# A change to a kernel

A Trainium2 kernel in raw Bass. Each change is traced through the code before it is run; then its result is given, and at the end why.

## The inputs

The reference program's inputs, by name, type and shape:

~~~text
x: float32 [3125, 64]
src: int32 [100000]
dst: int32 [100000]
edge_attr_32: float32 [100000, 32]
L1_gnn_We: float32 [32, 64]
L1_gnn_be: float32 [64]
L1_gnn_W1: float32 [64, 64]
L1_gnn_b1: float32 [64]
L1_gnn_gamma: float32 [64]
L1_gnn_beta: float32 [64]
L1_gnn_W2: float32 [64, 64]
L1_gnn_b2: float32 [64]
L2_gnn_W: float32 [64, 64]
L2_gnn_b: float32 [64]
L2_gnn_Wr: float32 [64, 64]
L2_gnn_br: float32 [64]
L3_gnn_W: float32 [64, 256]
L3_gnn_att_src: float32 [1, 4, 64]
L3_gnn_att_dst: float32 [1, 4, 64]
L3_gnn_bias: float32 [64]
~~~

## The kernel

This version passes the check below. Parts that the changes do not touch are left out, as marked.

~~~python
from contextlib import ExitStack
import concourse.bass as bass
from concourse import mybir
ALU = mybir.AluOpType
ACT = mybir.ActivationFunctionType
AX = mybir.AxisListType.X
F32 = mybir.dt.float32
F16 = mybir.dt.float16
BF16 = mybir.dt.bfloat16
I32 = mybir.dt.int32
P = 128
LO = 2048.0
class Count:
    def __init__(self, eng, sem):
        self.eng, self.sem, self.n, self.base = eng, sem, 0, 0
    def add(self, ins):
        ins.then_inc(self.sem, 1)
        self.n += 1
        return ins
    def here(self):
        self.eng.wait_ge(self.sem, self.base + self.n)
    def loop(self, i, per):
        self.base, self.n0, self.per = i * per, self.n, per
    def end(self, times):
        assert self.n - self.n0 == self.per, (self.n - self.n0, self.per)
        self.base, self.n = 0, self.n0 + self.per * times
def gnn_kernel(nc, x, dst, edges, We, be, W1, b1, gamma, beta, W2, b2, Wl, bl, Wr, br, Wg, att_s, att_d, bias_g, out):
    N, D = x.shape
    E = dst.shape[0]
    DE = edges.shape[1] - 2
    T = -(-N // P)
    W = 13
    K = 4
    WG = 11
    G = 22
    SLOT = P * K
    NW = W * WG * G
    ROW = 160
    R = E // ROW
    NC = WG * K
    KEY = T * W
    EC = DE + 2
    H = att_s.shape[1]
    TP = T * P
    BL = [(t, min(4, T - t)) for t in range(0, T, 4)]
    NB = len(BL)
    HOPS = 10
    EPS = 1e-5
    LAST = N - (T - 1) * P
    XS = 256.0
    S1 = D + 1
    RB = 6
    NG = 5
    NT = T // NG
    BANKS = ((0, 3, 2, 4, 5), (1, 0, 3, 2, 4), (5, 1, 0, 3, 2), (4, 5, 1, 0, 2), (3, 4, 5, 1, 2))
    EARLY = 15
    SEED = float(0x5F3759DF)
    RING = 3
    SLOTS = 2
    PART = ((0, 0, 6), (1, 2, 6), (1, 6, 13), (2, 5, 13), (3, 9, 13))
    NODES = ((0, 6), (2, 13), (5, 13), (9, 13))
    WIDE = [(T * (b_ - a_) + 1) // 2 * 2 for a_, b_ in NODES]
    OK = [sum(WIDE[:k]) for k in range(K + 1)]
    UNITS = ((0, 3), (3, 6), (6, 9), (9, WG))
    U = 3
    NU = len(UNITS)
    GE = 125
    GC = E // GE
    BIG = 3e38
    GS = H * D + H
    WIDEST = 16.0
    STEEP = 2.0 ** 40
    MOST = 2048.0
    with ExitStack() as ctx:
        def sb(name, shape, dt):
            return ctx.enter_context(nc.sbuf_tensor(name, shape, dt))
        def ps(name, shape, dt=F32):
            return ctx.enter_context(nc.psum_tensor(name, shape, dt))
        def sem(name):
            return ctx.enter_context(nc.semaphore(name))
        starts_d = nc.dram_tensor("starts_d", (256,), I32)
        C = sb("C", [P, T, TP], F16)
# ... lines 83 to 109 left out
        with ExitStack() as built:
            def bb(name, shape, dt):
                return built.enter_context(nc.sbuf_tensor(name, shape, dt))
            iota_p = bb("iota_p", [P, P], F16)
            iota_key = bb("iota_key", [P, OK[K]], F16)
            iota_j = bb("iota_j", [P, W, 2], F16)
            iota_t = bb("iota_t", [P, T, 2], F16)
            woff = bb("woff", [P, WG, K], F32)
            with ExitStack() as search:
                def tb(name, shape, dt):
                    return search.enter_context(nc.sbuf_tensor(name, shape, dt))
# ... lines 121 to 126 left out
                st_i = tb("st_i", [P, 2], I32)
            raw = bb("raw", [P, 2, WG, K, EC], I32)
            ohp = bb("ohp", [P, SLOTS * U, K, P], F16)
            ohk = bb("ohk", [P, SLOTS * U, OK[K]], F16)
            ohj = bb("ohj", [P, 2, W, NC], F16)
            oht = bb("oht", [P, 2, T, NC], F16)
            eahl = bb("eahl", [P, NC, 2 * DE + 1], F16)
            ki = bb("ki", [P, 2, WG, K], I32)
            key2 = bb("key2", [P, 2, WG, K, 2], F16)
            pl2 = bb("pl2", [P, 2, WG, K, 2], F16)
            dl16 = bb("dl16", [P, WG, K], F16)
            kt1 = bb("kt1", [P, WG, K], F16)
            tv16 = bb("tv16", [P, WG, K], F16)
        xs = sb("xs", [P, T, D], F32)
        with ExitStack() as layers:
            def lb(name, shape, dt):
                return layers.enter_context(nc.sbuf_tensor(name, shape, dt))
            GH = lb("GH", [P, 2, T, 2 * D], F16)
            plo = lb("plo", [P, 2, 4, D], F32)
            S = lb("S", [P, 2, 4, D], F32)
            V = lb("V", [P, 2, 4, D], F32)
# ... lines 148 to 152 left out
        F = sb("F", [P, T, 4 * S1], F16)
        FN = sb("FN", [P, T, 2 * S1], F16)
# ... lines 155 to 183 left out
        def gb(n, dt):
            a = place[0]
            place[0] += n * (1 if dt == F16 else 2)
            place[0] += place[0] % 2
            v_ = Cs[:, a:a + n * (1 if dt == F16 else 2)]
            return v_ if dt == F16 else v_.bitcast(dt)
# ... lines 190 to 217 left out
        gh_d = nc.dram_tensor("gh_d", (TP, 2 * D), F16).ap()
        ts_d = nc.dram_tensor("ts_d", (TP, GS), F32).ap()
        td_d = nc.dram_tensor("td_d", (TP, 2 * H), F32).ap()
# ... lines 221 to 234 left out
        s_rows = sem("s_rows")
        s_start = sem("s_start")
        s_startd = sem("s_startd")
        s_startrow = sem("s_startrow")
        s_raw = [sem(f"s_raw{i}") for i in range(2)]
        s_ki = sem("s_ki")
        s_kt = sem("s_kt")
        s_pl = sem("s_pl")
        s_ohj = sem("s_ohj")
        s_oht = sem("s_oht")
        s_oh = sem("s_oh")
        s_deg = sem("s_deg")
        s_ohused = sem("s_ohused")
        s_evict = sem("s_evict")
        s_chk = sem("s_chk")
        s_chks = sem("s_chks")
        s_wsq = sem("s_wsq")
        s_flag = sem("s_flag")
        s_wsqs = sem("s_wsqs")
# ... lines 254 to 260 left out
        AGO = WG
        HALVES = ((0, 6), (6, WG))
        def back(w):
            return RING if w >= RING else max(k for k in range(WG) if k % RING == w) * -1 + WG + w
        def attrs(par, w0, w1_):
            return raw[:, par].bitcast(F32).rearrange("p w k c -> p (w k) c")[:, w0 * K:w1_ * K, 2:]
        def by_act(h, b, t):
            return t % 10 != 8 if h == H - 1 or b in (0, NG - 1) else t % 5 != 3
        def steps(h, b, t):
            return sum(by_act(h_, b_, t_) for h_ in range(H) for b_ in range(NG) for t_ in range(T) if (h_, b_, t_) <= (h, b, t))
        def pairs_of(t0):
            return F[:, t0:t0 + NT, :].rearrange("p t (e l c) -> p (t e) l c", e=2, l=2)
        def unit(h, b, t):
            return (h * NG + b) * T + t
        TURN = {}
# ... lines 276 to 279 left out
        def before(h, b, j):
            mine = TURN[h, b, j]
            same = [n_ for (h_, b_, j_), n_ in TURN.items() if BANKS[b_][j_] == BANKS[b][j] and n_ < mine]
            return max(same) + 1 if same else 0
        def gathered(kk, i=None):
            return (g_gath[2 + (kk - 8) // 4], (kk - 8) % 4) if i is None else (g_gath[kk], i)
# ... lines 286 to 372 left out
        s_degacc = sem("s_degacc")
        s_hi = sem("s_hi")
        s_dif = sem("s_dif")
        s_lo = sem("s_lo")
        s_v = sem("s_v")
        s_g = sem("s_g")
# ... lines 379 to 381 left out
        def _(sp):
# ... lines 383 to 387 left out
            sp.wait_ge(s_startrow, 16)
            def load_half(g, par, half):
                w0, w1_ = HALVES[half]
                _, begins = nc.values_load_multi_w_load_instructions(
                    starts_row[0:1, bass.ds(g * WG + w0, w1_ - w0)], engines=[mybir.EngineType.SP], min_val=0, max_val=E,
                    skip_runtime_bounds_check_because="the starts are counts, and were held to E on the chip, and SLOT edges to no node follow the last one")
                for w, s in enumerate(begins):
                    sp.dma_start(raw[:, par, w0 + w], edges[bass.ds(s, SLOT), :].rearrange("(k p) c -> p k c", p=P)).then_inc(s_raw[par], 16)
            for g in range(2):
                for half in range(2):
                    load_half(g, g, half)
            with sp.Fori(0, G // 2 - 1) as i:
                for par in range(2):
                    g = i * 2 + (2 + par)
                    for half in range(2):
                        sp.wait_ge(s_lo, i * (2 * NU) + (par * NU + 2 * half + 2))
                        load_half(g, par, half)
            sp.wait_ge(s_degacc, 1)
            sp.wait_ge(s_eaev, G)
            sp.wait_ge(s_xpad, 1)
            sp.dma_start(xs[:, 0:T - 1, :], x[0:(T - 1) * P, :].rearrange("(t p) d -> p t d", p=P)).then_inc(s_x, 16)
            sp.dma_start(xs[0:LAST, T - 1, :], x[(T - 1) * P:N, :]).then_inc(s_x, 16)
            for e, a_ in enumerate((att_s, att_d)):
                sp.dma_start(att[:, e], a_.to_broadcast([P, H, D])).then_inc(s_x, 16)
            sp.wait_ge(s_flag, 1)
            dense = sp.value_load(flag[0:1, 0:1], min_val=0, max_val=1)
            def chunks(scan):
                with sp.Fori(0, GC) as ch:
                    sp.wait_ge(g_done, scan * GC + (ch + 1))
                    sp.dma_start(g_raw[0:GE, :], edges[bass.ds(ch * GE, GE), :]).then_inc(g_load, 16)
# ... lines 418 to 420 left out
            def general_hop(kk, par):
                with sp.If(dense == 0):
                    sp.wait_ge(s_gh, kk * NB + NB)
                    sp.dma_start(gh_d.rearrange("(t p) c -> p t c", p=P), GH[:, par]).then_inc(g_tab, 16)
                    sp.wait_ge(g_tab, kk * 16 + 16)
                    sp.sem_inc(g_pad, 1)
                    chunks(kk + 1)
# ... lines 428 to 458 left out
        def _(pool):
# ... lines 460 to 472 left out
            for k in range(K):
                pool.iota(iota_key[:, OK[k]:OK[k + 1]], pattern=[[1, WIDE[k]]], base=T * NODES[k][0], channel_multiplier=0, allow_small_or_imprecise_dtypes=True).then_inc(s_iota, 1)
            pool.iota(iota_j[:], pattern=[[1, W], [0, 2]], base=0, channel_multiplier=0, allow_small_or_imprecise_dtypes=True).then_inc(s_iota, 1)
            pool.iota(iota_t[:], pattern=[[1, T], [0, 2]], base=1, channel_multiplier=0, allow_small_or_imprecise_dtypes=True).then_inc(s_iota, 1)
            pool.iota(woff[:], pattern=[[W, WG], [0, K]], base=0, channel_multiplier=0, allow_small_or_imprecise_dtypes=True).then_inc(s_iota, 1)
            pool.wait_ge(s_rowidx, 1)
            for b in range(2):
                pool.indirect_dma_start(out=rows_i[:, b, :], out_offset=None, in_=dst.rearrange("(r c) -> r c", c=ROW),
                                        in_offset=bass.IndirectOffsetOnAxis(ap=row_i[:, b:b + 1], axis=0)).then_inc(s_rows, 16)
            pool.memset(C[:, :, NW:TP], 0.0).then_inc(s_iota, 1)
            pool.memset(eaT[0:S1, NW:TP], 0.0).then_inc(s_iota, 1)
            pool.memset(eahl[:, :, 2 * DE:2 * DE + 1], 1.0).then_inc(s_iota, 1)
            pool.wait_ge(s_iota, 12)
            pool.wait_ge(s_degacc, 1)
            pool.wait_ge(s_eaev, G)
            pool.memset(xs[:, T - 1, :], 0.0).then_inc(s_xpad, 1)
            pool.wait_ge(s_x, 64)
            def side(kk, b):
                t0, n = BL[b]
                m = kk * NB + b
                pool.wait_ge(s_xcu, m + (1 + (b == 0)))
                pool.tensor_tensor(xc[:, b % 2, 0:n, :], xs[:, t0:t0 + n, :], nrm[:, 3, t0:t0 + n, None].to_broadcast([P, n, D]), ALU.mult).then_inc(s_xc, 1)
            pool.wait_ge(s_flag, 1)
            dense = pool.value_load(flag[0:1, 0:1], min_val=0, max_val=1)
            def general_consts(done):
                pool.iota(g_iota, pattern=[[1, TP]], base=0, channel_multiplier=0, allow_small_or_imprecise_dtypes=True).then_inc(done, 1)
                pool.iota(g_jid, pattern=[[P, T]], base=0, channel_multiplier=1, allow_small_or_imprecise_dtypes=True).then_inc(done, 1)
                pool.memset(g_zero, 0.0).then_inc(done, 1)
                pool.memset(g_one, 1.0).then_inc(done, 1)
                pool.memset(g_ea, 1.0).then_inc(done, 1)
# ... lines 503 to 505 left out
            def general_hop(kk, which):
                with pool.If(dense == 0):
                    pool.wait_ge(g_tab, kk * 16 + 16)
                    pool.sem_inc(g_pad, 1)
                    with pool.Fori(0, GC) as ch:
                        pool.wait_ge(g_load, (kk + 1) * (16 * GC) + (ch * 16 + 16))
                        pool.sem_inc(g_pad, 1)
                        pool.indirect_dma_start(out=g_rows[0:GE, :], out_offset=None, in_=gh_d,
                                                in_offset=bass.IndirectOffsetOnAxis(ap=g_raw[0:GE, 0:1], axis=0)).then_inc(which[0], 16)
# ... lines 515 to 542 left out
            pool.wait_ge(s_am, 1)
            pool.partition_all_reduce(amax[:, 1, :], amax[:, 0, :], P, bass.bass_isa.ReduceOp.max).then_inc(s_A, 1)
            pool.wait_ge(s_flag3, 1)
            dense3 = pool.value_load(flag[0:1, 1:2], min_val=0, max_val=1)
# ... lines 547 to 565 left out
        def _(act):
# ... lines 567 to 575 left out
            WL = 16 * 16
            act.wait_ge(s_iota, 12)
            def positions(i, k):
                par = k % 2
                act.wait_ge(s_kt, i * 2 + (k + 1))
                act.activation(kt1[:], ki[:, 0], ACT.Identity, bias=onesP[:]).then_inc(s_pl, 1)
                act.wait_ge(s_ki, i * 2 + (k + 1))
                act.activation(pl2[:, par], ki[:, 1, :, :, None].to_broadcast([P, WG, K, 2]), ACT.Copy).then_inc(s_pl, 1)
            def high_attrs(i, k, u):
                w0, w1_ = UNITS[u]
                act.wait_ge(s_raw[k % 2], i * (16 * WG) + 16 * WG * (k // 2 + 1))
                act.activation(eahl[:, w0 * K:w1_ * K, 0:DE], attrs(k % 2, w0, w1_), ACT.Copy).then_inc(s_hi, 1)
            def low_attrs(i, k, u):
                w0, w1_ = UNITS[u]
                act.wait_ge(s_dif, i * (2 * NU) + (k * NU + u + 1))
                act.activation(eahl[:, w0 * K:w1_ * K, DE:2 * DE], attrs(k % 2, w0, w1_), ACT.Copy, scale=LO).then_inc(s_lo, 1)
            def evict(i, par, w):
                wi = i * (2 * WG) + (par * WG + w)
                act.wait_ge(s_ohused, wi + (AGO + 1))
                act.activation(C[:, :, bass.ds(wi * W, W)], pk[w % RING][:, 0:KEY].rearrange("p (j t) -> p t j", t=T), ACT.Copy).then_inc(s_evict, 1)
            def build_group(i, par, more):
                for w in range(WG):
                    evict(i, par, w)
                    if w in (0, 3):
                        low_attrs(i, par, 2 + w // 3)
                    if more and w in (6, 9):
                        low_attrs(i, par + 1, w // 3 - 2)
                    if more and w + 1 in [u_[1] for u_ in UNITS]:
                        high_attrs(i, par + 1, [u_[1] for u_ in UNITS].index(w + 1))
                    if more and w == 4:
                        positions(i, par + 1)
                act.activation(eaT[0:S1, bass.ds((i * 2 + par) * (WG * W), WG * W)], pea[par][0:65, 0:WG * W], ACT.Copy).then_inc(s_eaev, 1)
            positions(0, 0)
            for u in range(NU):
                high_attrs(0, 0, u)
            for u in range(2):
                low_attrs(0, 0, u)
            with act.Fori(0, G // 2 - 1) as i:
                for par in range(2):
                    build_group(i, par, True)
            build_group(G // 2 - 1, 0, True)
            build_group(G // 2 - 1, 1, False)
            def low(kk, b, extra=0):
                t0, n = BL[b]
                act.wait_ge(s_agg, kk * NB + (b + 1))
                if isinstance(kk, int) and kk >= 10:
                    if b >= 2 and kk != 11:
                        act.wait_ge(s_o, (kk - 10) // 2 * NB + b - 1)
                    elif kk == 11 and b < 2:
                        act.wait_ge(s_o, NB)
                    else:
                        act.wait_ge(s_free, kk * NB + NB + b - 1 + (b == 0))
                else:
                    act.wait_ge(s_free, kk * NB + (NB + b - 1 + (b == 0)))
                act.activation(plo[:, b % 2, 0:n, :], bank[:, b, 0:n * 2 * D].rearrange("p (t c) -> p t c", c=2 * D)[:, :, D:2 * D], ACT.Copy, scale=1.0 / LO).then_inc(s_plo, 1)
            def root(m, n):
                act.wait_ge(s_var, m + 1)
                act.activation(sd[:, 0:n], mv[:, 0:n, 1], ACT.Sqrt, bias=eps_c[:]).then_inc(s_sd, 1)
            act.wait_ge(s_dmax, 1)
            act.activation(nrm[:, 0:2, :], nrm[:, 2:4, :], ACT.Sqrt).then_inc(s_dsq, 1)
# ... lines 636 to 644 left out
            def l1_take(b):
                t0, n = BL[b]
                act.wait_ge(s_m7, b + 1)
                act.activation(zT[0:D, b % 2, 0:n * P], bank[0:D, 7, 0:n * P], ACT.Copy).then_inc(s_oT, 1)
            def l1_take2(b):
                t0, n = BL[b]
                act.wait_ge(s_h, b + 1)
                act.activation(eaT[0:D, t0 * P:(t0 + n) * P], bank[0:D, b, 0:n * P], ACT.Identity, bias=vecs[:, 0:1]).then_inc(s_hT, 1)
            for b in range(NB + 2):
                if b < NB:
# ... lines 655 to 659 left out
            act.wait_ge(s_bnv, 1)
            act.activation(bnv[:, 2:3], bnv[:, 1:2], ACT.Sqrt, bias=eps_c[0:D, :]).then_inc(s_bnsd, 1)
            act.wait_ge(s_bn, 1)
            for b, (t0, n) in enumerate(BL):
                act.activation(eaT[0:D, t0 * P:(t0 + n) * P], eaT[0:D, t0 * P:(t0 + n) * P], ACT.Relu, bias=bnv[:, 5:6], scale=bnv[:, 4:5]).then_inc(s_relu, 1)
                if b >= 1:
                    root(NB + b - 1, BL[b - 1][1])
# ... lines 667 to 669 left out
            def l2_take(b):
                n = BL[b][1]
                act.wait_ge(s_m7, NB + b + 1)
                act.activation(zT[:, b % 2, 0:n * P], bank[:, 7, 0:n * P], ACT.Copy).then_inc(s_oT, 1)
            def high_x(b):
                t0, n = BL[b]
                act.wait_ge(s_x3, b + 1)
                act.activation(V[:, b % 2, 0:n, :], xs[:, t0:t0 + n, :], ACT.Copy, scale=LO).then_inc(s_xh, 1)
                act.activation(GH[:, 1, t0:t0 + n, 0:D], xs[:, t0:t0 + n, :], ACT.Copy).then_inc(s_xh, 1)
            def turned(b):
                t0, n = BL[b]
                act.wait_ge(s_xt, b + 1)
                act.activation(xT[:, t0 * P:(t0 + n) * P], bank[:, b, 0:n * P], ACT.Copy).then_inc(s_xT, 1)
# ... lines 683 to 694 left out
            act.wait_ge(s_arg, 1)
            act.activation(ex[:], ex[:], ACT.Exp, scale=1.0 / XS).then_inc(s_exp, 1)
            act.wait_ge(s_flag3, 1)
            dense3 = act.value_load(flag[0:1, 1:2], min_val=0, max_val=1)
            with act.If(dense3 == 1):
                act.activation(small[0:1, 62:63], onesP[0:1, :], ACT.Sigmoid)
                act.wait_ge(s_den, 2)
                def high_f(h, g):
                    gi = h * NG + g
                    t0 = g * NT
                    act.wait_ge(s_vx, gi + 1)
                    if h:
                        act.wait_ge(s_Mu, unit(h - 1, NG - 1, t0 + NT - 1) + 1)
                    act.activation(pairs_of(t0)[:, :, 0, 0:D], Vx.rearrange("p t e d -> p (t e) d"), ACT.Copy, scale=1.0 / LO).then_inc(s_fhi, 1)
                    act.activation(F[:, t0:t0 + NT, :].rearrange("p t (a c) -> p t a c", c=S1)[:, :, :, D],
                                   den[:, :, :, h, t0:t0 + NT].rearrange("p e l t -> p t (e l)"), ACT.Copy).then_inc(s_fhi, 1)
                def take(h, b):
                    act.wait_ge(s_Mu, unit(h, b, T - 1) + 1)
                    act.wait_ge(s_post, h * NG + b)
                    for j in range(NT):
                        t = b * NT + j
                        act.activation(r1[:, j], bank[:, BANKS[b][j], 0:2 * S1], ACT.Identity, scale=ex[:, 1, h, t:t + 1]).then_inc(s_c2, 1)
                def copy_nad(blk):
                    act.wait_ge(s_nad, blk + 1)
                    act.activation(nadS, pnad, ACT.Copy).then_inc(s_nads, 1)
                    act.wait_ge(s_nads, blk + 1)
                for h in range(H):
                    for b in range(NG):
# ... lines 723 to 726 left out
                        for t in range(T):
# ... lines 728 to 736 left out
                            if by_act(h, b, t):
                                if mi >= RB:
                                    act.wait_ge(s_Mu, mi - RB + 1)
                                act.activation(Mr[:, mi % RB, :], nadS, ACT.Sigmoid, bias=steep[:, h, t:t + 1], scale=-STEEP / XS).then_inc(s_step, 1)
                take(H - 1, NG - 1)
                act.activation(small[0:1, 63:64], onesP[0:1, :], ACT.Sqrt)
# ... lines 743 to 753 left out
        def _(v):
# ... lines 755 to 763 left out
            for b in range(2):
                c.add(v.tensor_scalar(fs[:], fb[:], wlo[:, b:b + 1], None, ALU.is_lt, ALU.add, accum_out=cnt[:, b:b + 1]))
                c.here()
            c.add(v.tensor_scalar(cnt[:, 2:4], cnt[:, 0:2], -1.0, 0.0, ALU.add, ALU.max))
            c.here()
            v.tensor_copy(row_i[:], cnt[:, 2:4]).then_inc(s_rowidx, 1)
# ... lines 770 to 776 left out
            c.here()
            c.add(v.tensor_scalar(cnt[:, 0:2], cnt[:, 6:8], float(E), None, ALU.min))
            c.here()
            v.tensor_copy(st_i[:], cnt[:, 0:2]).then_inc(s_start, 1)
            def pairs(ap, n):
                return ap.rearrange("p (n e) -> p n e", e=2)[:, None, :, :].to_broadcast([P, n, ap.shape[1] // 2, 2])
            def along(one_hots, ramp, values):
                n = ramp.shape[1]
                v_ = values.rearrange("p w k -> p (w k)").rearrange("p (m e) -> p m e", e=2)[:, None, :, :].to_broadcast([P, n, NC // 2, 2])
                return v.tensor_tensor(one_hots.rearrange("p n (m e) -> p n m e", e=2), ramp[:, :, None, :].to_broadcast([P, n, NC // 2, 2]), v_, ALU.is_equal)
            def keys(i, k, step):
                par = k % 2
                edge = raw[:, par]
                c.here()
                if step == 0:
                    v.wait_ge(s_raw[par], i * (16 * WG) + 16 * WG * (k // 2 + 1))
                    if k:
                        v.wait_ge(s_pl, i * 4 + 2 * k)
                    v.tensor_scalar(ki[:, 0], edge[:, :, :, 0], 7, None, ALU.arith_shift_right).then_inc(s_kt, 1)
                    c.add(v.tensor_tensor(dl16[:], edge[:, :, :, 1], woff[:], ALU.subtract))
                    v.tensor_scalar(ki[:, 1], edge[:, :, :, 0], 127, None, ALU.bitwise_and).then_inc(s_ki, 1)
                elif step == 1:
                    v.wait_ge(s_kt, i * 2 + (k + 1))
                    c.add(v.scalar_tensor_tensor(key2[:, par], dl16[:, :, :, None].to_broadcast([P, WG, K, 2]), float(T), ki[:, 0, :, :, None].to_broadcast([P, WG, K, 2]), ALU.mult, ALU.add))
                    c.add(v.tensor_scalar(woff[:], woff[:], float(W * WG), None, ALU.add))
                    if k:
                        v.wait_ge(s_ohused, i * (2 * WG) + (k - 1) * WG + AGO)
                    along(ohj[:, par], iota_j[:], dl16[:]).then_inc(s_ohj, 1)
                    v.wait_ge(s_pl, i * 4 + (2 * k + 1))
                    c.add(v.scalar_tensor_tensor(tv16[:], dl16[:], W - 0.5, kt1[:], ALU.is_lt, ALU.mult))
                else:
                    along(oht[:, par], iota_t[:], tv16[:]).then_inc(s_oht, 1)
            def rest(i, k, u):
                w0, w1_ = UNITS[u]
                v.wait_ge(s_hi, i * (2 * NU) + (k * NU + u + 1))
                v.tensor_tensor(attrs(k % 2, w0, w1_), attrs(k % 2, w0, w1_), eahl[:, w0 * K:w1_ * K, 0:DE], ALU.subtract).then_inc(s_dif, 1)
            def build_unit(i, par, u):
                w0, w1_ = UNITS[u]
                n = w1_ - w0
                o = u % SLOTS * U
                v.wait_ge(s_ohused, i * (2 * WG) + (par * WG + AGO + (UNITS[u - SLOTS][1] if u >= SLOTS else UNITS[u + SLOTS][1] - WG)))
                for k in range(K):
                    half = WIDE[k] // 2
                    v.tensor_tensor(ohk[:, o:o + n, OK[k]:OK[k + 1]].rearrange("p w (n e) -> p w n e", e=2), pairs(iota_key[:, OK[k]:OK[k + 1]], n),
                                    key2[:, par, w0:w1_, k, None, :].to_broadcast([P, n, half, 2]), ALU.is_equal)
                v.tensor_tensor(ohp[:, o:o + n].rearrange("p w k (n e) -> p (w k) n e", e=2), pairs(iota_p[:], n * K),
                                pl2[:, par, w0:w1_].rearrange("p w k e -> p (w k) e")[:, :, None, :].to_broadcast([P, n * K, P // 2, 2]), ALU.is_equal).then_inc(s_oh, 1)
            def build_group(i, par, more):
                v.wait_ge(s_pl, i * 4 + (2 * par + 2))
                for u in range(NU):
                    build_unit(i, par, u)
                    if u < 2:
                        rest(i, par, u + 2)
                    elif more:
                        rest(i, par + 1, u - 2)
                    if more and u:
                        keys(i, par + 1, u - 1)
            for step in range(3):
                keys(0, 0, step)
            c.here()
            for u in range(2):
                rest(0, 0, u)
            with v.Fori(0, G // 2 - 1) as i:
                c.loop(i, 2 * 4)
                for par in range(2):
                    build_group(i, par, True)
                c.end(G // 2 - 1)
            build_group(G // 2 - 1, 0, True)
            build_group(G // 2 - 1, 1, False)
            v.wait_ge(s_deg, 1)
            v.tensor_copy(dego[:], pdeg[:, 0:T]).then_inc(s_degacc, 1)
            v.sem_inc(s_free, NB)
            WL = 16 * 16
# ... lines 850 to 853 left out
            c.add(v.tensor_reduce(chk[:, 0:1], bank[:, 7, 0:T], AX, ALU.add))
            c.add(v.tensor_scalar(nrm[:, 3, :], bank[:, 7, 0:T], 1.0, None, ALU.max))
            c.add(v.tensor_copy(wlrT[:], bank[:, 7, P:P + D]))
            c.here()
            c.add(v.tensor_scalar(nrm[:, 2, :], dego[:], 1.0, None, ALU.max))
            c.here()
            c.add(v.tensor_scalar(small[:, 0:T], nrm[:, 3, :], MOST, None, ALU.is_gt))
# ... lines 861 to 875 left out
            def ends(done, n_):
                for e in range(2):
                    last = v.tensor_copy(g_sd[0:GE, e:e + 1], g_raw[0:GE, e:e + 1])
                    last.then_inc(done, 1)
            with v.If(dense == 0):
# ... lines 881 to 899 left out
                v.wait_ge(g_close, 2)
                v.tensor_scalar(nrm[:, 3, :], bank[:, 7, 0:T], 1.0, None, ALU.max).then_inc(g_taken, 1)
                v.tensor_scalar(nrm[:, 2, :], dego[:], 1.0, None, ALU.max).then_inc(g_taken, 1)
                v.wait_ge(g_taken, NB + 3)
            v.sem_inc(s_dmax, 1)
            def general_hop(kk):
                with v.If(dense == 0):
                    with v.Fori(0, GC) as ch:
                        v.wait_ge(g_load, (kk + 1) * (16 * GC) + (ch * 16 + 16))
                        v.wait_ge(g_done, (kk + 1) * GC + (ch + 1))
                        v.tensor_copy(g_sd[0:GE, 1:2], g_raw[0:GE, 1:2]).then_inc(g_vH, 1)
                        v.wait_ge(g_vH, kk * GC + (ch + 1))
                        v.tensor_scalar(g_ohd[0:GE, :], g_iota[0:GE, :], g_sd[0:GE, 1:2], None, ALU.is_equal).then_inc(g_oh, 1)
# ... lines 913 to 925 left out
            def cols(row, t0, n):
                return nrm[:, row, t0:t0 + n, None].to_broadcast([P, n, D])
            def split(src, par, t0, n):
                c.here()
                c.add(v.tensor_scalar(GH[:, par, t0:t0 + n, 0:D], src, 1.0 / LO, None, ALU.mult))
                c.here()
                v.scalar_tensor_tensor(GH[:, par, t0:t0 + n, D:2 * D], GH[:, par, t0:t0 + n, 0:D], -LO, src, ALU.mult, ALU.add).then_inc(s_gh, 1)
# ... lines 933 to 938 left out
            def high(b, n):
                return bank[:, b, 0:n * 2 * D].rearrange("p (t c) -> p t c", c=2 * D)[:, :, 0:D]
            def sums(kk, b, frees):
                t0, n = BL[b]
                v.wait_ge(s_plo, kk * NB + (b + 1))
                c.here()
                ins = v.tensor_tensor(S[:, b % 2, 0:n, :], high(b, n), plo[:, b % 2, 0:n, :], ALU.add)
                if frees:
                    ins.then_inc(s_free, 1)
                    v.wait_ge(s_free, kk * NB + (NB + b + 1))
                else:
                    c.add(ins)
                    c.here()
                return S[:, b % 2, 0:n, :]
            def l0_block(kk, b, par):
                t0, n = BL[b]
                s_ = sums(kk, b, True)
                c.add(v.tensor_tensor(s_, s_, cols(2, t0, n), ALU.mult))
                c.here()
                v.wait_ge(s_xc, kk * NB + (b + 1))
                v.wait_ge(s_gh, kk * NB + (NB + b - 1 + (b == 0)))
                v.tensor_tensor(V[:, b % 2, 0:n, :], s_, xc[:, b % 2, 0:n, :], ALU.add).then_inc(s_xcu, 1)
                v.wait_ge(s_xcu, kk * NB + (b + 3))
                split(V[:, b % 2, 0:n, :], par, t0, n)
# ... lines 963 to 1074 left out
            def low_x(b):
                t0, n = BL[b]
                v.wait_ge(s_xh, 2 * b + 2)
                v.scalar_tensor_tensor(GH[:, 1, t0:t0 + n, D:2 * D], GH[:, 1, t0:t0 + n, 0:D], -LO, V[:, b % 2, 0:n, :], ALU.mult, ALU.add).then_inc(s_xl, 1)
# ... lines 1079 to 1142 left out
                def scaled(h, g):
                    gi = h * NG + g
                    t0 = g * NT
                    v.wait_ge(s_xw, gi + 1)
                    if gi:
                        v.wait_ge(s_F, gi)
                    v.tensor_tensor(Vx, pxw.rearrange("p (t d) -> p t d", d=D)[:, :, None, :].to_broadcast([P, NT, 2, D]),
                                    E2[:, :, h, t0:t0 + NT].rearrange("p e t -> p t e")[:, :, :, None].to_broadcast([P, NT, 2, D]), ALU.mult).then_inc(s_vx, 1)
                def low_f(h, g):
                    gi = h * NG + g
                    t0 = g * NT
                    v.wait_ge(s_fhi, 2 * gi + 2)
                    c.add(v.scalar_tensor_tensor(pairs_of(t0)[:, :, 1, 0:D], pairs_of(t0)[:, :, 0, 0:D], -LO, Vx.rearrange("p t e d -> p (t e) d"), ALU.mult, ALU.add))
                    c.here()
                    v.tensor_scalar(FN[:, t0:t0 + NT, :], F[:, t0:t0 + NT, 2 * S1:4 * S1], -1.0, None, ALU.mult).then_inc(s_F, 1)
                def evicted(h, b):
                    for j in range(NT):
                        t = b * NT + j
                        v.wait_ge(s_c2, TURN[h, b, j] + 1)
                        v.scalar_tensor_tensor(r1[:, j], bank[:, BANKS[b][j], 2 * S1:4 * S1], ex[:, 3, h, t:t + 1], r1[:, j], ALU.mult, ALU.add).then_inc(s_ring, 1)
                def post(h, b):
                    t0 = b * NT
                    v.wait_ge(s_ring, TURN[h, b, NT - 1] + 1)
                    c.add(v.scalar_tensor_tensor(q, r1[:, :, S1:2 * S1], 1.0 / LO, r1[:, :, 0:S1], ALU.mult, ALU.add))
                    c.here()
                    c.add(v.tensor_scalar(rd[:], q[:, :, D], 1e-16 * XS, float(H), ALU.add, ALU.mult))
                    c.here()
                    c.add(v.reciprocal(rd[:], rd[:]))
                    c.here()
                    c.add(v.tensor_tensor(q[:, :, 0:D], q[:, :, 0:D], rd[:, :, None].to_broadcast([P, NT, D]), ALU.mult))
                    c.here()
                    v.tensor_tensor(acc[:, t0:t0 + NT, :], acc[:, t0:t0 + NT, :], q[:, :, 0:D], ALU.add).then_inc(s_post, 1)
# ... lines 1175 to 1248 left out
            with v.Else():
# ... lines 1250 to 1263 left out
                with v.Fori(0, GC) as ch:
# ... lines 1265 to 1271 left out
                    with v.Fori(0, T) as t:
# ... lines 1273 to 1276 left out
                        v.wait_ge(g_vM, ch * (4 * T) + (t * 4 + 3))
                        v.tensor_reduce(g_mx, g_val, AX, ALU.max).then_inc(g_vM, 1)
                        v.wait_ge(g_vM, ch * (4 * T) + (t * 4 + 4))
                        v.tensor_tensor(g_nm[:, bass.ds(t, 1), :], g_nm[:, bass.ds(t, 1), :], g_mx[:, None, :], ALU.max).then_inc(g_vM, 1)
                    v.wait_ge(g_vM, ch * (4 * T) + (4 * T + 1))
                    v.sem_inc(g_mxd, 1)
# ... lines 1283 to 1297 left out
                with v.Fori(0, H) as h:
                    with v.Fori(0, GC) as ch:
# ... lines 1300 to 1306 left out
                        v.wait_ge(g_vT, k_ + 3)
                        v.scalar_tensor_tensor(g_w[0:GE, H:2 * H], g_w[0:GE, 0:H], 0.2, g_w[0:GE, 0:H], ALU.mult, ALU.max).then_inc(g_vT, 1)
                        v.wait_ge(g_vT, k_ + 4)
                        v.tensor_tensor(g_w[0:GE, 2 * H:3 * H], g_w[0:GE, H:2 * H], g_rd[0:GE, 0:H], ALU.subtract).then_inc(g_wa, 1)
# ... lines 1311 to 1318 left out
                    for q_ in range(4):
                        a_, z_ = 7 * q_, min(7 * q_ + 7, T)
                        v.tensor_copy(g_num[:, a_:z_, :], bank[:, q_, 0:(z_ - a_) * S1].rearrange("p (t c) -> p t c", c=S1)).then_inc(g_acc, 1)
                    w_ = g_ws[:, 2, :, bass.ds(h, 1)]
# ... lines 1323 to 1339 left out
        def _(pe):
# ... lines 1341 to 1348 left out
            with pe.Fori(0, G // 2) as i:
                for par in range(2):
                    g = i * 2 + par
                    pe.wait_ge(s_ohj, g + 1)
                    pe.wait_ge(s_oht, g + 1)
                    for w in range(WG):
                        wi = g * WG + w
                        r = w % RING
                        o = w % (SLOTS * U)
                        if w in [u_[0] for u_ in UNITS]:
                            u = [u_[0] for u_ in UNITS].index(w)
                            pe.wait_ge(s_lo, g * NU + (u + 1))
                            pe.wait_ge(s_oh, g * NU + (u + 1))
                        pe.wait_ge(s_evict, wi + (1 + AGO - back(w)))
                        if w == 0:
                            pe.matmul(pea[par][0:65, 0:3 * (TP - NW)].rearrange("p (a j) -> p a j", a=3), ident16[:, 0:65], C[:, 0:3, NW:TP], start=True, stop=False)
                        for q_, (k, j0, j1) in enumerate(PART):
                            a_ = OK[k] + T * (j0 - NODES[k][0])
                            pe.matmul(pk[r][:, T * j0:T * j1], ohp[:, o, k], ohk[:, o, a_:a_ + T * (j1 - j0)], start=q_ == 0, stop=q_ == len(PART) - 1)
                        for k, (j0, j1) in enumerate(NODES):
                            ch = w * K + k
                            pe.matmul(pdeg[:, 0:T], ohp[:, o, k], oht[:, par, :, ch], start=False, stop=False)
                            last = pe.matmul(pea[par][0:65, w * W + j0:w * W + j1], eahl[:, ch, :], ohj[:, par, j0:j1, ch], start=False, stop=w == WG - 1 and k == K - 1)
                        last.then_inc(s_ohused, 1)
            pe.matmul(pdeg[:, 0:T], ident16[:], C[:, 0, NW:NW + T], start=False, stop=True).then_inc(s_deg, 1)
            WL = 16 * 16
# ... lines 1375 to 1385 left out
            def zeros(banks, cols_, start, sem_=None):
                for b_ in banks:
                    last = pe.matmul(bank[:, b_, 0:cols_], g_zero[0:1, 0:P], g_zero[0:1, 0:cols_], start=start, stop=not start)
                    if sem_ is not None:
                        last.then_inc(sem_, 1)
                return last
# ... lines 1392 to 1445 left out
            def squares(b):
                if b == 3:
                    pe.wait_ge(s_wsq, 1)
                    pe.matmul(bank[0:1, 7, 0:GS + H], onesP[0:D, :], wsq[0:D, :], start=True, stop=True).then_inc(s_wsqs, 1)
# ... lines 1450 to 1454 left out
            def l1_sum(b):
                t0, n = BL[b]
                pe.wait_ge(s_o, b + 1)
                if b >= 1:
                    pe.wait_ge(s_oT, b)
                pe.matmul(bank[0:D, 7, 0:n * P], weS[:], eaT[0:S1, t0 * P:(t0 + n) * P], start=True, stop=False)
                for j in range(n):
                    last = pe.matmul(bank[0:D, 7, j * P:(j + 1) * P], z[:, b % 2, j, 0:D], ident[:], start=False, stop=j == n - 1)
                last.then_inc(s_m7, 1)
            def l1_up(b):
                t0, n = BL[b]
                pe.wait_ge(s_oT, b + 1)
                pe.matmul(bank[0:D, b, 0:n * P], w1[:], zT[0:D, b % 2, 0:n * P], start=True, stop=True).then_inc(s_h, 1)
            def after1(b):
                if b >= 1:
                    l1_sum(b - 1)
                if b >= 2:
                    l1_up(b - 2)
# ... lines 1473 to 1483 left out
            def l2_turn(b):
                n = BL[b][1]
                pe.wait_ge(s_o, NB + b + 1)
                pe.wait_ge(s_xc, 9 * NB + b + 1)
                pe.wait_ge(s_oT, NB + b)
                for j in range(n):
                    last = pe.matmul(bank[:, 7, j * P:(j + 1) * P], z[:, b % 2, j, :], ident[:], start=j == 0, stop=j == n - 1)
                last.then_inc(s_m7, 1)
            def l2_down(b):
                n = BL[b][1]
                pe.wait_ge(s_oT, NB + b + 1)
                for j in range(n):
                    last = pe.matmul(bank[:, b, j * D:(j + 1) * D], zT[:, b % 2, j * P:(j + 1) * P], wlrT[:], start=j == 0, stop=j == n - 1)
                last.then_inc(s_y, 1)
            def l3_turn(b):
                t0, n = BL[b]
                pe.wait_ge(s_xl, b + 1)
                for j in range(n):
                    last = pe.matmul(bank[:, b, j * P:(j + 1) * P], GH[:, 1, t0 + j, :], ident16[:], start=j == 0, stop=j == n - 1)
                last.then_inc(s_xt, 1)
            def after2(b):
                if b >= 1:
                    l2_turn(b - 1)
                if b >= 2:
                    l2_down(b - 2)
                if b >= 4:
                    l3_turn(b - 4)
# ... lines 1511 to 1528 left out
                def xw(h, g, blk):
                    gi = h * NG + g
                    if gi:
                        pe.wait_ge(s_vx, gi)
                    pe.wait_ge(s_nads, blk + 1)
                    for j in range(NT):
                        for e in range(2):
                            last = pe.matmul(pxw[:, j * D:(j + 1) * D], xT[:, (g * NT + j) * P:(g * NT + j + 1) * P], whl[:, e, h * D:(h + 1) * D], start=j == 0 and e == 0, stop=j == NT - 1 and e == 1)
                    last.then_inc(s_xw, 1)
                def nad(h, b):
                    for a_, z_ in ((0, 4 * P), (4 * P, NG * P)):
                        for e in range(2):
                            last = pe.matmul(pnad[:, a_:z_], nad_w[:, h, e, :], xT[:, b * NT * P + a_:b * NT * P + z_], start=e == 0, stop=e == 1)
                    last.then_inc(s_nad, 1)
                def plain(k, t_, t, start):
                    pe.matmul(bank[:, k, 2 * S1:4 * S1], C[:, t, t_ * P:(t_ + 1) * P], FN[:, t, :], start=start, stop=False)
                def masked(k, mi, j, t, a_, z_, start):
                    return pe.matmul(bank[:, k, a_:z_], Mr[:, mi % RB, j * P:(j + 1) * P], F[:, t, a_:z_], start=start, stop=t == T - 1)
# ... lines 1547 to 1625 left out
_INS = ["L1_gnn_We", "L1_gnn_be", "L1_gnn_W1", "L1_gnn_b1", "L1_gnn_gamma", "L1_gnn_beta", "L1_gnn_W2", "L1_gnn_b2",
        "L2_gnn_W", "L2_gnn_b", "L2_gnn_Wr", "L2_gnn_br", "L3_gnn_W", "L3_gnn_att_src", "L3_gnn_att_dst", "L3_gnn_bias"]
_OUTS = [((3125, 64), "float32")]
def kernel(**inputs):
# ... lines 1630 to 1638 left out
    after = _np.zeros((512, packed["edges"].shape[1]), packed["edges"].dtype)
# ... lines 1640 to 1642 left out
    for name, a in packed.items():
        arrays[f"in_{name}_dram"] = a
        args.append(nc.dram_tensor(f"in_{name}_dram", a.shape, _mybir.dt.from_np(a.dtype), kind="ExternalInput").ap())
    for i, (shape, dtype) in enumerate(_OUTS):
        dt = _mybir.dt.from_np(_np.dtype(dtype))
        args.append(nc.dram_tensor(f"out_{i}_dram", shape, dt, kind="ExternalOutput").ap())
# ... lines 1649 to 1653 left out
~~~

## The check

Each version is built for the chip and then run in the instruction-level simulator with its race detector on. The run must end, and the outputs must be finite and agree with the reference within bounds. A version can fail by a data race, a semaphore race, a deadlock, NaN or inf, wrong values, a read of memory that it has not written, or a refusal by the build. The simulator fills memory that was never written with NaN and refuses most reads of bytes that still belong to an earlier tile.

## Change 1, to the kernel above

~~~diff
--- before.py
+++ after.py
@@ -1,3 +1,4 @@
+import math
 from contextlib import ExitStack
 import concourse.bass as bass
 from concourse import mybir
@@ -64,6 +65,10 @@
     UNITS = ((0, 3), (3, 6), (6, 9), (9, WG))
     U = 3
     NU = len(UNITS)
+    BELL = (0, 2)
+    STRETCH = 8.0
+    ONE = (math.log(2.0 / math.sqrt(math.pi))) ** 0.5 - 1.7e-4
+    FAR = 1000.0
     GE = 125
     GC = E // GE
     BIG = 3e38
@@ -133,6 +138,9 @@
             eahl = bb("eahl", [P, NC, 2 * DE + 1], F16)
             ki = bb("ki", [P, 2, WG, K], I32)
             key2 = bb("key2", [P, 2, WG, K, 2], F16)
+            key1 = bb("key1", [P, 2, WG], F16)
+            bell = bb("bell", [P, 2, WG], F32)
+            peak = bb("peak", [P, 1], F32)
             pl2 = bb("pl2", [P, 2, WG, K, 2], F16)
             dl16 = bb("dl16", [P, WG, K], F16)
             kt1 = bb("kt1", [P, WG, K], F16)
@@ -241,6 +249,10 @@
         s_kt = sem("s_kt")
         s_pl = sem("s_pl")
         s_ohj = sem("s_ohj")
+        s_bias = sem("s_bias")
+        s_key1 = sem("s_key1")
+        s_bell = sem("s_bell")
+        s_peak = sem("s_peak")
         s_oht = sem("s_oht")
         s_oh = sem("s_oh")
         s_deg = sem("s_deg")
@@ -400,7 +412,7 @@
                 for par in range(2):
                     g = i * 2 + (2 + par)
                     for half in range(2):
-                        sp.wait_ge(s_lo, i * (2 * NU) + (par * NU + 2 * half + 2))
+                        sp.wait_ge(s_lo, i * 4 + (par * 2 + half + 1))
                         load_half(g, par, half)
             sp.wait_ge(s_degacc, 1)
             sp.wait_ge(s_eaev, G)
@@ -482,6 +494,7 @@
             pool.memset(C[:, :, NW:TP], 0.0).then_inc(s_iota, 1)
             pool.memset(eaT[0:S1, NW:TP], 0.0).then_inc(s_iota, 1)
             pool.memset(eahl[:, :, 2 * DE:2 * DE + 1], 1.0).then_inc(s_iota, 1)
+            pool.memset(peak[:], ONE).then_inc(s_peak, 1)
             pool.wait_ge(s_iota, 12)
             pool.wait_ge(s_degacc, 1)
             pool.wait_ge(s_eaev, G)
@@ -582,34 +595,48 @@
                 act.wait_ge(s_ki, i * 2 + (k + 1))
                 act.activation(pl2[:, par], ki[:, 1, :, :, None].to_broadcast([P, WG, K, 2]), ACT.Copy).then_inc(s_pl, 1)
             def high_attrs(i, k, u):
-                w0, w1_ = UNITS[u]
+                w0, w1_ = HALVES[u]
                 act.wait_ge(s_raw[k % 2], i * (16 * WG) + 16 * WG * (k // 2 + 1))
                 act.activation(eahl[:, w0 * K:w1_ * K, 0:DE], attrs(k % 2, w0, w1_), ACT.Copy).then_inc(s_hi, 1)
             def low_attrs(i, k, u):
-                w0, w1_ = UNITS[u]
-                act.wait_ge(s_dif, i * (2 * NU) + (k * NU + u + 1))
+                w0, w1_ = HALVES[u]
+                act.wait_ge(s_dif, i * 4 + (k * 2 + u + 1))
                 act.activation(eahl[:, w0 * K:w1_ * K, DE:2 * DE], attrs(k % 2, w0, w1_), ACT.Copy, scale=LO).then_inc(s_lo, 1)
             def evict(i, par, w):
                 wi = i * (2 * WG) + (par * WG + w)
                 act.wait_ge(s_ohused, wi + (AGO + 1))
                 act.activation(C[:, :, bass.ds(wi * W, W)], pk[w % RING][:, 0:KEY].rearrange("p (j t) -> p t j", t=T), ACT.Copy).then_inc(s_evict, 1)
+            def bells(i, k, u):
+                w0, w1_ = UNITS[u]
+                if u == 0:
+                    act.wait_ge(s_key1, i * 2 + (k + 1))
+                    act.activation(bell[:, k % 2], key1[:, k % 2], ACT.Identity, bias=peak[:], scale=STRETCH).then_inc(s_bias, 1)
+                    act.wait_ge(s_bias, i * 2 + (k + 1))
+                for w in range(w0, w1_):
+                    last = act.activation(ohk[:, w % (SLOTS * U), OK[1]:OK[2]], iota_key[:, OK[1]:OK[2]], ACT.Gelu, bias=bell[:, k % 2, w:w + 1], scale=-STRETCH)
+                last.then_inc(s_bell, 1)
             def build_group(i, par, more):
                 for w in range(WG):
                     evict(i, par, w)
-                    if w in (0, 3):
-                        low_attrs(i, par, 2 + w // 3)
-                    if more and w in (6, 9):
-                        low_attrs(i, par + 1, w // 3 - 2)
-                    if more and w + 1 in [u_[1] for u_ in UNITS]:
-                        high_attrs(i, par + 1, [u_[1] for u_ in UNITS].index(w + 1))
+                    if w == 2:
+                        bells(i, par, 2)
+                    if more and w == 8:
+                        bells(i, par + 1, 0)
+                    if w == 0:
+                        low_attrs(i, par, 1)
+                    if more and w == 9:
+                        low_attrs(i, par + 1, 0)
+                    if more and w in (5, 10):
+                        high_attrs(i, par + 1, w // 10)
                     if more and w == 4:
                         positions(i, par + 1)
                 act.activation(eaT[0:S1, bass.ds((i * 2 + par) * (WG * W), WG * W)], pea[par][0:65, 0:WG * W], ACT.Copy).then_inc(s_eaev, 1)
+            act.wait_ge(s_peak, 1)
             positions(0, 0)
-            for u in range(NU):
+            for u in range(2):
                 high_attrs(0, 0, u)
-            for u in range(2):
-                low_attrs(0, 0, u)
+            low_attrs(0, 0, 0)
+            bells(0, 0, 0)
             with act.Fori(0, G // 2 - 1) as i:
                 for par in range(2):
                     build_group(i, par, True)
@@ -799,6 +826,10 @@
                     v.wait_ge(s_kt, i * 2 + (k + 1))
                     c.add(v.scalar_tensor_tensor(key2[:, par], dl16[:, :, :, None].to_broadcast([P, WG, K, 2]), float(T), ki[:, 0, :, :, None].to_broadcast([P, WG, K, 2]), ALU.mult, ALU.add))
                     c.add(v.tensor_scalar(woff[:], woff[:], float(W * WG), None, ALU.add))
+                    c.here()
+                    if k >= 2:
+                        v.wait_ge(s_bias, i * 2 + (k - 1))
+                    v.tensor_scalar(key1[:, par], key2[:, par, :, 1, 0], FAR, -FAR, ALU.min, ALU.max).then_inc(s_key1, 1)
                     if k:
                         v.wait_ge(s_ohused, i * (2 * WG) + (k - 1) * WG + AGO)
                     along(ohj[:, par], iota_j[:], dl16[:]).then_inc(s_ohj, 1)
@@ -807,8 +838,8 @@
                 else:
                     along(oht[:, par], iota_t[:], tv16[:]).then_inc(s_oht, 1)
             def rest(i, k, u):
-                w0, w1_ = UNITS[u]
-                v.wait_ge(s_hi, i * (2 * NU) + (k * NU + u + 1))
+                w0, w1_ = HALVES[u]
+                v.wait_ge(s_hi, i * 4 + (k * 2 + u + 1))
                 v.tensor_tensor(attrs(k % 2, w0, w1_), attrs(k % 2, w0, w1_), eahl[:, w0 * K:w1_ * K, 0:DE], ALU.subtract).then_inc(s_dif, 1)
             def build_unit(i, par, u):
                 w0, w1_ = UNITS[u]
@@ -816,6 +847,8 @@
                 o = u % SLOTS * U
                 v.wait_ge(s_ohused, i * (2 * WG) + (par * WG + AGO + (UNITS[u - SLOTS][1] if u >= SLOTS else UNITS[u + SLOTS][1] - WG)))
                 for k in range(K):
+                    if k == 1 and u in BELL:
+                        continue
                     half = WIDE[k] // 2
                     v.tensor_tensor(ohk[:, o:o + n, OK[k]:OK[k + 1]].rearrange("p w (n e) -> p w n e", e=2), pairs(iota_key[:, OK[k]:OK[k + 1]], n),
                                     key2[:, par, w0:w1_, k, None, :].to_broadcast([P, n, half, 2]), ALU.is_equal)
@@ -825,17 +858,16 @@
                 v.wait_ge(s_pl, i * 4 + (2 * par + 2))
                 for u in range(NU):
                     build_unit(i, par, u)
-                    if u < 2:
-                        rest(i, par, u + 2)
-                    elif more:
-                        rest(i, par + 1, u - 2)
+                    if u == 0:
+                        rest(i, par, 1)
+                    elif more and u == 3:
+                        rest(i, par + 1, 0)
                     if more and u:
                         keys(i, par + 1, u - 1)
             for step in range(3):
                 keys(0, 0, step)
             c.here()
-            for u in range(2):
-                rest(0, 0, u)
+            rest(0, 0, 0)
             with v.Fori(0, G // 2 - 1) as i:
                 c.loop(i, 2 * 4)
                 for par in range(2):
@@ -1357,8 +1389,10 @@
                         o = w % (SLOTS * U)
                         if w in [u_[0] for u_ in UNITS]:
                             u = [u_[0] for u_ in UNITS].index(w)
-                            pe.wait_ge(s_lo, g * NU + (u + 1))
+                            pe.wait_ge(s_lo, g * 2 + (1 + (u >= 2)))
                             pe.wait_ge(s_oh, g * NU + (u + 1))
+                            if u in BELL:
+                                pe.wait_ge(s_bell, g * len(BELL) + (BELL.index(u) + 1))
                         pe.wait_ge(s_evict, wi + (1 + AGO - back(w)))
                         if w == 0:
                             pe.matmul(pea[par][0:65, 0:3 * (TP - NW)].rearrange("p (a j) -> p a j", a=3), ident16[:, 0:65], C[:, 0:3, NW:TP], start=True, stop=False)
~~~

### Trace

**Step 1, the diff in order.**
- `import math`; constants `BELL = (0, 2)`, `STRETCH = 8.0`, `ONE`, `FAR = 1000.0`.
- New SBUF tiles in `built`: `key1` (F16, 44 B per partition), `bell` (F32, 88 B), `peak` (4 B).
- New semaphores `s_bias`, `s_key1`, `s_bell`, `s_peak`.
- SP: the `s_lo` threshold before reloads of `raw` counts halves, not units.
- Pool: `peak` is set to `ONE`.
- ACT: `high_attrs` and `low_attrs` use `HALVES`; new `bells` writes `ohk[..., OK[1]:OK[2]]` for units 0 and 2 with `ACT.Gelu`; positions in `build_group` and the prologue move.
- DVE: `keys` step 1 writes `key1`; `rest` uses halves; `build_unit` skips k == 1 for units 0 and 2; the calls of `rest` move.
- PE: new `s_lo` thresholds and a wait on `s_bell`.

**Step 2, reload of `raw`.** Is a reload early? `low_attrs` now makes 2 increments of `s_lo` per group. Group 2 (i=0, par=0, half 0) waits for 1, half 1 for 2; group 3 waits for 3 and 4. For i=9, par=1, half=1 the threshold is 36+2+2=40, which is groups 0 to 19, and the load is group 21. Readers of columns 0 and 1 are `ki` and `dl16` in `keys` step 0, issued at u=1. The `dl16` write is counted and `c.here()` opens steps 1 and 2; `s_kt` and `s_ki` lead through ACT's `positions` to the increments of `s_lo`. `rest(i, par + 1, 0)` at u=3 follows them. The reload is ordered.

**Step 3, `eahl`.** Half 0 covers windows 0 to 5. `high_attrs(i, par + 1, 0)` is issued at w == 5 after `evict` of 5, which waits `s_ohused` for wi+1, so PE has finished windows 0 to 5. Half 1 (6 to 10) is rewritten at w == 10 after `evict` 10. The low part of half 0 is rewritten at w == 9, and half 1 at w == 0 of the next group, both later still. PE for unit 0 and 1 waits `g * 2 + 1`, for units 2 and 3 `g * 2 + 2`. Unit 1 ends at window 6, exclusive, equal to half 0's end. These thresholds cover every window read.

**Step 4, `s_hi` and `s_dif` order.** The prologue gives `s_hi` = 2; `rest(0,0,0)` waits 1, `rest(0,0,1)` at u=0 waits 2. ACT issues `low_attrs(0,0,0)` waiting `s_dif` 1, and at w=0 waits 2. At group 1, `rest(..., 0)` waits `s_hi` 3, given at w=5. ACT's w=9 waits `s_dif` 3. DVE reaches it after `build_unit` 3, which needs `s_ohused` for 6 windows only. No cycle appears.

**Step 5, slots of `ohk`.** Slots are w % 6. `bells(i, par, 2)` writes slots 0 to 2 after `evict` 2, so windows 0 to 2 are consumed. `bells(i, par + 1, 0)` writes slots 0 to 2 after `evict` 8, so windows 6 to 8 are consumed. DVE writes the other column ranges, disjoint from `OK[1]:OK[2]`. Units 1 and 3 use slots 3 to 5 and DVE still writes all of those. PE waits `s_bell` g*2+1 and g*2+2: group 0 has 1 from the prologue and 2 at w=2; group 1 has 3 at w=8 and 4 at its w=2; group 21 needs 43 and 44, which the 22 groups supply.

**Step 6, could `s_bell` deadlock?** ACT at w=8 waits `s_key1` for the next group. DVE writes it at u=2 in step 1, after `build_unit` 2, which needs 3 windows used. Before it are waits on `s_kt` and `s_bias`. PE needs window 8 before `evict` 8, and its `s_bell` value came from w=2. Nothing waits backwards.

**Step 7, `key1` and `bell` reuse.** For k=2, `s_bias` >= 2i+1 means group 2i has been read. For k=1 there is no new wait: group 2i+1 overwrites the parity of group 2i-1. DVE's `build_unit` 2 of group 2i already waited for windows of group 2i, PE waited `s_bell` of that group, and ACT's bias instruction of group 2i-1 preceded it with its completion waited. So it is ordered. `bell[:, k % 2]` for group g is last read at w=2 of g, and is rewritten for g+2 much later on the same engine, after PE had consumed the result.

**Step 8, first writes and legality.** `peak` is written by Pool and waited for by `act.wait_ge(s_peak, 1)`. `iota_key` is covered by `s_iota` 12. `key2` is complete through `c.here()` before `key1` reads it. `key1` is not added to `c`, so the count of 8 in `c.loop(i, 2 * 4)` is unchanged: per group `dl16`, `key2`, `woff`, `tv16`. Biases are `[P, 1]` F32. Growth is 136 B of payload, small.

**Step 9, what value does `bells` write?** The removed `is_equal` gave 1 where iota equals key and 0 elsewhere. The Trainium skill's ScalarE page gives an ACTIVATE as func(scale * in + bias). Here the argument is -8*j + 8*key + `ONE`. `ONE` = sqrt(ln(2/sqrt(pi))) - 0.00017: 2/1.77245 = 1.12838, its log 0.12078, the root 0.34754, so about 0.3474. That point is where (2/sqrt(pi))*exp(-x*x) is 1, a bell curve. The function written is `ACT.Gelu`, x times the normal distribution function.
- j == key: x = 0.347, Gelu about 0.347*0.636 = 0.22, not 1.
- j = key - 1: x = 8.35, Gelu about 8.35, not 0.
- j = key - 100: about 800.
- j > key: x <= -7.65, about 0.

So one edge with key 200 writes a ramp over every column from 50 up to 200. `WIDE[1]` is 276 with T=25, and edges beyond the window, cut off by equality before, fill every column. No later line thresholds the result.

**Step 10, where do the values go?** PE multiplies `ohp` by these columns into `pk`, and `evict` copies them to `C` in F16. An entry is a sum over the edges with one low source index, commonly thousands at most, below the F16 limit of 65504 unless many such edges meet. With `FAR` = 1000 one edge gives at most about 7600. Window 8 of group 21 starts at node 3107, so the padding windows (9 and 10) fall in unit 3, outside `BELL`. Finite wrong counts are the likelier form, with inf possible under concentration.

**Step 11, could the general path hide it?** `dense` selects a path that rebuilds from the edges. Its flag comes in part from `bank[:, 7, 0:T]`, whose matmul is left out. `eahl`'s ones column through `ohj` supplies a degree row in `eaT` that does not depend on `ohk`; if the flag rests on that, `C` goes unchecked. If it rests on `C`, the fallback may run. The printed lines do not decide this.

**Step 12, weighing.** Ordering, counts and slots close. The fault met on every schedule is the function: `ACT.Gelu` at `ONE` yields 0.22 for a match and a growing ramp below it, in units 0 and 2 of every group, so `C` holds false adjacency counts. The forecast is finite outputs that miss the reference, with overflow to inf and a masking fallback as the lesser chances.

Verdict before the run: it gives wrong values (chance of passing: 8 in 100).

### Result

The version produced NaN or inf.

~~~text
NonfiniteError: GH has 5910 nonfinite elements, 18.035888671875%
~~~

## Trying a fix

Step 9 found it: `ACT.Gelu` in `bells` writes 0.22 for a match and a ramp below it. False counts in `C` likely inflate each hop until `GH` overflows F16; 5910 is 18.04% of 32768, one four-tile block. A repair needs an exact 1 and 0.

~~~diff
--- before.py
+++ after.py
@@ -67,6 +67,6 @@
     NU = len(UNITS)
     BELL = (0, 2)
-    STRETCH = 8.0
-    ONE = (math.log(2.0 / math.sqrt(math.pi))) ** 0.5 - 1.7e-4
+    STRETCH = 0.125
+    ONE = 0.0
     FAR = 1000.0
     GE = 125
@@ -614,6 +614,10 @@
                     act.wait_ge(s_bias, i * 2 + (k + 1))
                 for w in range(w0, w1_):
-                    last = act.activation(ohk[:, w % (SLOTS * U), OK[1]:OK[2]], iota_key[:, OK[1]:OK[2]], ACT.Gelu, bias=bell[:, k % 2, w:w + 1], scale=-STRETCH)
+                    last = act.activation(ohk[:, w % (SLOTS * U), OK[1]:OK[2]], iota_key[:, OK[1]:OK[2]], ACT.Square, bias=bell[:, k % 2, w:w + 1], scale=-STRETCH)
                 last.then_inc(s_bell, 1)
+                act.wait_ge(s_bell, i * (4 * len(BELL)) + (k * (2 * len(BELL)) + 2 * BELL.index(u) + 1))
+                o = w0 % (SLOTS * U)
+                hot = ohk[:, o:o + w1_ - w0, OK[1]:OK[2]]
+                act.activation(hot, hot, ACT.Relu, bias=onesP[:], scale=-1.0 / (STRETCH * STRETCH)).then_inc(s_bell, 1)
             def build_group(i, par, more):
                 for w in range(WG):
@@ -1393,5 +1397,5 @@
                             pe.wait_ge(s_oh, g * NU + (u + 1))
                             if u in BELL:
-                                pe.wait_ge(s_bell, g * len(BELL) + (BELL.index(u) + 1))
+                                pe.wait_ge(s_bell, g * (2 * len(BELL)) + 2 * (BELL.index(u) + 1))
                         pe.wait_ge(s_evict, wi + (1 + AGO - back(w)))
                         if w == 0:
~~~

With `STRETCH` 0.125, the squared distance is 0 for a match and at least 1/64 otherwise, so `ACT.Relu` of 1 minus 64 times it gives exactly 1 or 0. Keys held to 1000 keep squares near 27500, inside F16. `s_bell` now rises twice per unit, and both waits count that. The risks are the `ACT.Square` form and an ordering fault hidden so far; both look small. Chance of passing: 82 in 100.

The patched version passed the check.

The pass confirms that replacing `ACT.Gelu` by the squared distance and `ACT.Relu` removes the failure; the check reads outputs and not `C`. The pass does not show by which route, or in which hop, `GH` first became nonfinite, and the patched version was not run on a chip. The patch cures the fault and keeps `bells` for units 0 and 2. It gives up the single activation per window for a second pass behind a wait on `s_bell`. `peak` and `import math` stay, now without effect.

## Why change 1 failed

The rule is the arithmetic of the lines, with func(scale * in + bias) from the ScalarE page of the Trainium skill: a function that stands in for a one-hot must, as stored, give 1 at a match and 0 at every other distance that can occur. Before the change, `is_equal` gave this for any key, however far. A chip evaluating Gelu would also build a wrong `C` (not run).

The trace in hindsight. Step 10 went wrong. It traced the ramp into `C` and stopped at "Finite wrong counts are the likelier form", assuming that a finite `C` keeps the outputs finite. It never visited the hops. `HOPS = 10`, `l0_block` with its `split`, and `GH` in F16 were printed. With step 9's own numbers, the edge with key 200 adds about 27,600 over the 25 columns of one node (50 to 74); two such factors give about 7.6e8, above the roughly 1.34e8 that `split` can store after 1/2048. This is an estimate: it leaves out the size and signs of the features and the factors from `nrm`, part of whose code is left out, so it shows that overflow is within reach and not that it must come after two hops. Step 12 then ranked overflow as a lesser chance.

Step 10 also calls windows 9 and 10 of group 21 padding. Window 9 starts at 21*143 + 9*13 = 3120, so it still holds nodes 3120 to 3124; only window 10, from 3133, is padding. Step 9's function and values stand, and the patched version showed no second fault.

To carry over. When an activation replaces a comparison that builds a one-hot, evaluate it at a match and at far misses. If it is unbounded, carry the size through every repeated product to each F16 write on the way before choosing between wrong values and overflow.
